# A change to a kernel

A Trainium2 kernel in raw Bass. Each change is traced through the code before it is run; then its result is given, and at the end why.

## The inputs

From the reference program:

~~~python
kernel_name = 'mk_prb_d1_jaxref_r4_9ba0bd'
~~~

The reference program's inputs, by name, type and shape:

~~~text
L0_attn_hidden_states: float32 [1, 2048, 512]
L0_attn_Wq: float32 [512, 384]
L0_attn_Wk: float32 [512, 384]
L0_attn_Wv: float32 [512, 768]
L0_attn_Wa: float32 [512, 6]
L0_attn_Wb: float32 [512, 6]
L0_attn_Wg: float32 [512, 768]
L0_attn_Wo: float32 [768, 512]
L0_attn_conv_wq: float32 [384, 4]
L0_attn_conv_wk: float32 [384, 4]
L0_attn_conv_wv: float32 [768, 4]
L0_attn_A_log: float32 [6]
L0_attn_dt_bias: float32 [6]
L0_attn_norm_weight: float32 [128]
L0_ffn_gate_cp: float32 [8134]
L0_ffn_up_cp: float32 [8134]
L0_ffn_down_cp: float32 [8134]
~~~

## The kernel

This version passes the check below. Parts that the changes do not touch are left out, as marked.

~~~python
import concourse.bass as bass
from concourse import mybir
from contextlib import ExitStack
import numpy as np
F32 = mybir.dt.float32
F16 = mybir.dt.float16
BF16 = mybir.dt.bfloat16
U8 = mybir.dt.uint8
ALU = mybir.AluOpType
ACT = mybir.ActivationFunctionType
T_ALL, D = 2048, 512
HB = D // 128
ST = 512
# ... lines 14 to 17 left out
NPAIR = NH // 2
# ... lines 19 to 26 left out
IB = INTER // 128
SUB = 32
NSUB = CH // SUB
NINST = NSUB * NCH * NH
W_SCALE = 64.0
# ... lines 32 to 34 left out
MID = 64
NW = 8
# ... lines 37 to 61 left out
def group_shapes(knot, start, powers, step):
# ... lines 63 to 66 left out
    for g in range(IB):
        for b in range(HB):
# ... lines 69 to 78 left out
            for e, j in enumerate(single):
                basis[j, b, g, b, 8 + e], sample[g, b, e] = 1.0, j
            turn[g, b] = high[0]
    basis = basis.reshape(128, HB, NP, 128).transpose(0, 2, 1, 3).reshape(128, NP * HB * 128) * W_SCALE
    hi = basis.astype(np.float16)
    tables = np.concatenate([sample.ravel(), ((sample - MID) * step).ravel(), turn.ravel()])
    return dict(basis_hi=hi, basis_lo=(basis - hi).astype(np.float16), tables=tables.astype(np.float32),
                gknot=np.ascontiguousarray(kn[member].transpose(1, 0, 2)).astype(np.float32).reshape(128, IB * HB),
# ... lines 87 to 102 left out
        self.at, self.n = at, 0
# ... lines 104 to 106 left out
def bank_uses():
# ... lines 108 to 114 left out
    order += [(i % 2, u) for i, u in enumerate(ring)] + [(2, ("sums",)), (4, ("ab",))]
# ... lines 116 to 143 left out
class Preparation:
    def __init__(self, nc, A, scr, P, sb, sem, stage, spline, split):
        self.nc, self.A, self.scr, self.P = nc, A, scr, P
# ... lines 147 to 150 left out
        def part(width):
# ... lines 152 to 154 left out
        self.ctrl = part(5 * n).rearrange("p (m k r) -> p m k r", m=3, k=5)
        self.co = part(6 * n).rearrange("p (k m a r) -> p k m a r", k=3, m=3, a=2)
        self.t1, self.t2 = (part(2 * n).rearrange("p (m a r) -> p m a r", m=3, a=2) for _ in range(2))
        self.frac = part(2 * NCR).rearrange("p (a r) -> p a r", a=2)
# ... lines 159 to 161 left out
        self.staged = [sem(f"staged{i}") for i in range(NSTG)]
        self.ab_in, self.small_in, self.hi_done, self.lo_done = sem("ab_in"), sem("small_in"), sem("hi_done"), sem("lo_done")
        self.const_made, self.padded, self.gathered = sem("const_made"), sem("padded"), sem("gathered")
        self.ctrl_in, self.sp_step, self.coef_out = sem("ctrl_in"), sem("sp_step"), sem("coef_out")
        self.nw_ready, self.nega_ready, self.coef_hi, self.coef_lo = (
            sem("nw_ready"), sem("nega_ready"), sem("coef_hi"), sem("coef_lo"))
        self.cleared = sem("cleared")
        self.pieces = [(A.Wk, 0, 0), (A.Wq, 0, KD)]
        self.pieces += [(A.Wg, 384 * i, 2 * KD + VD + 384 * i) for i in range(2)]
        self.pieces += [(A.Wv, 384 * i, 2 * KD + 384 * i) for i in range(2)]
    def parts(self, i):
        P = self.P
# ... lines 174 to 183 left out
    def load_piece(self, eng, i):
        if i >= NSTG:
            eng.wait_ge(self.lo_done, self.count(i - NSTG))
        if i < len(self.pieces):
            w, c0, _ = self.pieces[i]
            src = w.rearrange("(b p) n -> p b n", p=128)[:, :, c0:c0 + 384]
        else:
            h0 = 3 * (i - len(self.pieces))
            src = self.A.Wo.rearrange("(h p) n -> p h n", p=128)[:, h0:h0 + 3, :]
        eng.dma_start(self.parts(i)[0], src).then_inc(self.staged[i % NSTG], 16)
    def load_decay_weights(self, sp):
        sp.dma_start(self.ab_stage[:, :, 0:NH], self.A.Wa.rearrange("(b p) n -> p b n", p=128)).then_inc(self.ab_in, 16)
        sp.dma_start(self.ab_stage[:, :, NH:2 * NH], self.A.Wb.rearrange("(b p) n -> p b n", p=128)).then_inc(self.ab_in, 16)
    def load_small(self, sp):
        A, P, small_in = self.A, self.P, self.small_in
        sp.dma_start(P.dtb[:], A.dt_bias.partition_broadcast(128)).then_inc(small_in, 16)
        sp.dma_start(P.nega[:], A.A_log.partition_broadcast(128)).then_inc(small_in, 16)
        for b in range(NPAIR):
            for which, w in enumerate((A.cwk, A.cwq)):
                sp.dma_start(P.taps[:, NPAIR * which + b, :], w[128 * b:128 * b + 128, :]).then_inc(small_in, 16)
        sp.dma_start(P.taps[:, NQK:NBLK, :], A.cwv.rearrange("(b p) t -> p b t", p=128)).then_inc(small_in, 16)
        sp.dma_start(self.nw[:], A.nw.rearrange("(p a) -> p a", a=1)).then_inc(small_in, 16)
        sp.dma_start(self.frac[:, 0, :], A.frac).then_inc(small_in, 16)
    SMALL = 16 * (2 + 2 * NPAIR + 3)
    def pad_control_points(self, sp):
        A, scr, padded = self.A, self.scr, self.padded
        for m, cp in enumerate((A.gate_cp, A.up_cp, A.down_cp)):
# ... lines 211 to 215 left out
    def gather_control_points(self, sp):
        scr, runs = self.scr, self.A.runs
        sp.wait_ge(self.padded, 12 * 16)
        for c0, c1, j0 in runs:
            src = bass.AP(tensor=scr.pad.tensor, offset=scr.pad.offset + j0,
                          ap=[[NCP + 3, 3], [1, 5], [1, c1 - c0]])
            sp.dma_start(scr.ctrl[:, :, c0:c1], src, allow_slow_non_contiguous=c1 - c0 == 1).then_inc(self.gathered, 16)
# ... lines 223 to 225 left out
    def store_coefficients(self, sp):
        sp.wait_ge(self.coef_lo, 1)
        sp.dma_start(self.scr.rows.rearrange("(q i) n -> q (i n)", q=128), self.rows).then_inc(self.coef_out, 16)
        for a in range(2):
            for part in range(2):
                sp.dma_start(self.scr.coef[part, :, a, :].rearrange("k (q r) -> q k r", r=NCR),
                             self.dsp[:, part, 4 * a:4 * a + 4, :]).then_inc(self.coef_out, 16)
    COEF_OUT = 16 * (1 + 4)
    def decay_weights_high(self, act):
        act.wait_ge(self.ab_in, 32)
        self.nc.scalar.activation(self.P.wab_hi[:], self.ab_stage[:], ACT.Copy, scale=W_SCALE).then_inc(self.hi_done, 1)
    def piece_high(self, act, i):
        act.wait_ge(self.staged[i % NSTG], 16 * (i // NSTG + 1))
        src, hi, _ = self.parts(i)
        if i == len(self.pieces):
            act.wait_ge(self.small_in, self.SMALL)
            self.nc.scalar.activation(self.nw_s[:], self.nw[:], ACT.Copy, scale=W_SCALE).then_inc(self.nw_ready, 1)
            act.wait_ge(self.nw_ready, 1)
        scale = W_SCALE if i < len(self.pieces) else self.nw_s[:]
        self.nc.scalar.activation(hi, src, ACT.Copy, scale=scale).then_inc(self.hi_done, 1)
    def decay_rates(self, act):
        P = self.P
# ... lines 248 to 250 left out
        self.nc.scalar.activation(P.nega[:], P.nega[:], ACT.Copy, scale=-1.0).then_inc(self.nega_ready, 1)
    def decay_weights_low(self, dve):
        dve.wait_ge(self.hi_done, 3)
        self.nc.vector.scalar_tensor_tensor(out=self.P.wab_lo[:], in0=self.ab_stage[:], scalar=W_SCALE, in1=self.P.wab_hi[:],
                                            op0=ALU.mult, op1=ALU.subtract).then_inc(self.lo_done, 1)
    def piece_low(self, dve, i):
        dve.wait_ge(self.hi_done, self.count(i))
        src, hi, lo = self.parts(i)
        scale = W_SCALE if i < len(self.pieces) else self.nw_s[:]
        self.nc.vector.scalar_tensor_tensor(out=lo, in0=src, scalar=scale, in1=hi,
                                            op0=ALU.mult, op1=ALU.subtract).then_inc(self.lo_done, 1)
    def spline_coefficients(self, dve):
# ... lines 263 to 276 left out
        link(nc.vector.tensor_tensor(t1, p1, p2, ALU.subtract))
        link(nc.vector.tensor_tensor(t2, p3, p0, ALU.subtract))
        link(nc.vector.tensor_scalar(t2, t2, 0.5, None, ALU.mult))
        link(stt(out=c3, in0=t1, scalar=1.5, in1=t2, op0=ALU.mult, op1=ALU.add))
        link(nc.vector.tensor_tensor(t2, p2, p0, ALU.subtract))
# ... lines 282 to 297 left out
        nc.vector.tensor_scalar(hi, exact, W_SCALE, None, ALU.mult).then_inc(self.coef_hi, 1)
        dve.wait_ge(self.coef_hi, 1)
        stt(out=lo, in0=exact, scalar=W_SCALE, in1=hi, op0=ALU.mult, op1=ALU.subtract).then_inc(self.coef_lo, 1)
# ... lines 301 to 328 left out
def attend(nc, A, scr, P, nst=NST):
    uses, per = bank_uses()
    with ExitStack() as ctx:
        def sb(name, shape, dt=F32):
            return ctx.enter_context(nc.sbuf_tensor(name, shape, dt))
        def sem(name):
            return ctx.enter_context(nc.semaphore(name))
# ... lines 336 to 380 left out
        full = [sem(f"full{i}") for i in range(8)]
        done = [sem(f"done{i}") for i in range(8)]
        x_in, ln_step, ln_stats, ln_rstd, xn_ready = sem("x_in"), sem("ln_step"), sem("ln_stats"), sem("ln_rstd"), sem("xn_ready")
        xhi_ready, spilled = sem("xhi_ready"), sem("spilled")
        ab_ready, ab_exp, ab_ln, g_ready = sem("ab_ready"), sem("ab_exp"), sem("ab_ln"), sem("g_ready")
        dve_step, t32_step = sem("dve_step"), sem("t32_step")
        halo_used, raw_ready, cv_ready, silu_done, sq_ready = (
            sem("halo_used"), sem("raw_ready"), sem("cv_ready"), sem("silu_done"), sem("sq_ready"))
        dec_ready, nk_ready, ks_ready = sem("dec_ready"), sem("nk_ready"), sem("ks_ready")
        gm_ready, a_masked = sem("gm_ready"), sem("a_masked")
        taps_ready, tap_step, v_conv = sem("taps_ready"), sem("tap_step"), sem("v_conv")
        b_out, b_in, t_out, tt_out, tbd_in, w_in = (sem(n) for n in ("b_out", "b_in", "t_out", "tt_out", "tbd_in", "w_in"))
        ss_ready, t6_ready, rn_ready, og_ready, oghi_ready = (
            sem("ss_ready"), sem("t6_ready"), sem("rn_ready"), sem("og_ready"), sem("oghi_ready"))
        xr_in = [sem(f"xr_in{i}") for i in range(2)]
        y_out = [sem(f"y_out{i}") for i in range(2)]
        prep = Preparation(nc, A, scr, P, sb, sem,
# ... lines 398 to 400 left out
        late_full, late_done = sem("late_full"), sem("late_done")
# ... lines 402 to 405 left out
        x_v = A.x.rearrange("(s t p) d -> s p t d", t=NCH, p=128)
        y_v = scr.y.rearrange("(s t p) d -> s t p d", t=NCH, p=128)
        xr_v = A.x.rearrange("(s t p) d -> s t p d", t=NCH, p=128)
# ... lines 409 to 419 left out
        def _(pe):
# ... lines 421 to 425 left out
            def split_product(out, w_hi, w_lo, x_hi_, x_lo_, swap, first=True, last=True):
                todo = ((w_hi, x_hi_), (w_hi, x_lo_), (w_lo, x_hi_))
                for i, (w, xx) in enumerate(todo):
# ... lines 429 to 470 left out
            def token_sums(s):
# ... lines 472 to 474 left out
                for i, mask in enumerate((P.upto, P.after, P.ones)):
# ... lines 476 to 485 left out
            def chunk_scores(s, c):
# ... lines 487 to 492 left out
                for p, heads in enumerate(KQ_HEADS):
                    ps, f = claim(("KQ", c, p), s)
                    for k, h in enumerate(heads):
# ... lines 496 to 672 left out
        def _(dve):
# ... lines 674 to 680 left out
            def ln_moments(s):
# ... lines 682 to 686 left out
                link_ln(v.tensor_tensor(ln_d[:], stats[:, :, 1], stats[:, :, 4], ALU.subtract), 2)
# ... lines 688 to 693 left out
            def ln_apply(s):
                dve.wait_ge(ln_rstd, s.val(1, 1))
                for t in range(NCH):
                    v.tensor_scalar(xb[:, t, :], xb[:, t, :], mv[:, t, 0:1], rstd[:, t:t + 1],
                                    ALU.subtract, ALU.mult).then_inc(xn_ready, 1)
            def xn_parts(s, tiles):
                for t in tiles:
# ... lines 701 to 703 left out
                    v.tensor_tensor(x_lo[:, :, cols], ps[:].rearrange("p (b c) -> p b c", b=HB), x_hi[:, :, cols],
                                    ALU.subtract).then_inc(d, 1)
# ... lines 706 to 709 left out
            def decays(s):
# ... lines 711 to 714 left out
                link(v.scalar_tensor_tensor(out=z[:], in0=ab[:, :, 0:NH], scalar=1.0 / W_SCALE,
                                            in1=P.dtb[:].unsqueeze(1).broadcast_to([128, NCH, NH]), op0=ALU.mult, op1=ALU.add))
                link(v.tensor_scalar(nb[:], ab[:, :, NH:2 * NH], -1.0 / W_SCALE, None, ALU.mult))
# ... lines 718 to 725 left out
            def convolve(s, blocks):
                for i in range(TAPS):
                    for n in blocks:
# ... lines 729 to 732 left out
                        src = raw[:, n % 3, i:i + ST]
                        out = cv[:, n % 2, :]
                        w = P.taps[:, n, i:i + 1]
                        if i == 0:
                            ins = v.tensor_scalar(out, src, w, None, ALU.mult)
                        else:
                            dve.wait_ge(dve_step, last[n])
                            ins = v.scalar_tensor_tensor(out=out, in0=src, scalar=w, in1=out, op0=ALU.mult, op1=ALU.add)
# ... lines 741 to 757 left out
            def query_scales(s):
# ... lines 759 to 761 left out
                v.tensor_scalar(eq[:], ps[:, 0:NCHH], DK * EPS / W_SCALE ** 2, None, ALU.mult).then_inc(d, 1)
# ... lines 763 to 767 left out
            def scores(s, c):
                for hf in range(2):
                    ready(dve, ("D", c, hf), s)
                for p, heads in enumerate(KQ_HEADS):
# ... lines 772 to 774 left out
                    for k, h in enumerate(heads):
# ... lines 776 to 781 left out
            def invert_blocks(s):
# ... lines 783 to 793 left out
                half = SUB // 2
                done_to = [ones, ones]
                for j in range(SUB - 1):
                    n = SUB - 1 - j
                    todo = []
                    for k in range(2):
                        c0, c1 = half * k, min(half * (k + 1), j + 1)
                        if c0 < c1:
                            prod = tmp[:, half * half * k:half * half * k + n * (c1 - c0)]
# ... lines 803 to 808 left out
                    for k, c0, c1, prod in todo:
                        dve.wait_ge(t32_step, done_to[k])
                        rest = tv[:, j + 1:SUB, c0:c1]
                        done_to[k] = step(v.tensor_tensor(rest, rest, prod, ALU.subtract))
# ... lines 813 to 819 left out
            def solve(s):
                dve.wait_ge(v_conv, s.val(NV, NV - 1))
                for k in range(NCH + 3):
# ... lines 823 to 829 left out
                    if 0 <= c < NCH:
                        filled(dve, ("Y", c), s)
                        ps, d = out_of(("Y", c))
                        v.tensor_tensor(T1[:, c % 2, :, :], Tbd[0:64, NH * c:NH * c + NH, 0:64], heads64(ps, 0),
                                        ALU.subtract).then_inc(d, 1)
                        for hf in range(2):
# ... lines 836 to 838 left out
                            v.tensor_tensor(ws, ws, heads3(ps), ALU.subtract).then_inc(d, 1)
                    c = k - 3
                    if 0 <= c < NCH:
# ... lines 842 to 846 left out
                        v.tensor_tensor(w, w, heads64(ps, 0), ALU.subtract).then_inc(d, 1)
# ... lines 848 to 873 left out
            def mean_squares(s, c):
                dve.wait_ge(ss_ready, s.val(NCH, c + 1))
                v.scalar_tensor_tensor(out=t6[:, c % 2, :], in0=ss[:, c % 2, :], scalar=1.0 / (DV * W_SCALE ** 2),
# ... lines 877 to 884 left out
            def og_part(s, c):
                for hf in range(2):
# ... lines 887 to 889 left out
                    v.tensor_tensor(og_lo[:, hs, :], heads3(ps), og_hi[:, hs, :], ALU.subtract).then_inc(d, 1)
            def residual(s, c):
# ... lines 892 to 898 left out
                v.scalar_tensor_tensor(out=xr[:, c % 2, :], in0=ps[:], scalar=W_SCALE ** -2, in1=xr[:, c % 2, :],
# ... lines 900 to 982 left out
        def _(act):
            sc = nc.scalar
            def xn_high(s, tiles):
                if not s.first() and tiles[0] == 0:
                    act.wait_ge(spilled, s.val(32, 0))
                for t in tiles:
                    filled(act, ("ln", t), s)
                    ps, _ = out_of(("ln", t))
                    sc.activation(x_hi[:, :, CH * t:CH * t + CH], ps[:].rearrange("p (b c) -> p b c", b=HB),
                                  ACT.Copy).then_inc(xhi_ready, 1)
            def decays(s):
                act.wait_ge(ab_ready, s.val(1, 1))
                sc.activation(e1[:], az[:], ACT.Exp, scale=-1.0).then_inc(ab_exp, 1)
                sc.activation(eb[:], nb[:], ACT.Exp).then_inc(ab_exp, 1)
                act.wait_ge(ab_exp, s.val(2, 1))
                sc.activation(ln1[:], e1[:], ACT.Ln, bias=P.ones[:, 0:1]).then_inc(ab_ln, 1)
            def gates(s, c, h):
# ... lines 1000 to 1004 left out
                sc.activation(gate[:, c, 384 * h:384 * h + 384], ps[:, 0:384], ACT.Silu, scale=1.0 / W_SCALE).then_inc(d, 1)
            def raw_out(s, n):
# ... lines 1007 to 1015 left out
                sc.activation(raw[:, n % 3, TAPS - 1:], ps[:], ACT.Copy, scale=1.0 / W_SCALE).then_inc(d, 1)
            def v_taps(s, n):
# ... lines 1018 to 1027 left out
                for t in range(TAPS):
                    dst = cv[:, n % 2, :] if t == 0 else tap_products[i % 2][:, t - 1, :]
                    ins = sc.activation(dst, raw[:, n % 3, t:t + ST], ACT.Copy, scale=P.taps[:, n, t:t + 1])
                ins.then_inc(taps_ready, 1)
            def v_tokens(s, n):
# ... lines 1033 to 1037 left out
                for c in range(NCH):
                    ins = sc.activation(V[:, c, n, :], ps[:, 128 * c:128 * c + 128], ACT.Copy, scale=nk[:, ch(c, n):ch(c, n) + 1])
                ins.then_inc(d, 1)
            def silu(s, n):
# ... lines 1042 to 1049 left out
                sc.activation(dst, cv[:, n % 2, :], ACT.Silu).then_inc(silu_done, 1)
            def decay_exps(s):
                ready(act, ("sums",), s)
                tot = sums[:, 2 * NCHH:3 * NCHH].rearrange("p (c b r) -> p c b r", c=NCH, r=2)
                sc.activation(gam[:], sums[:, 0:NCHH], ACT.Exp).then_inc(dec_ready, 1)
                sc.activation(suf[:], sums[:, NCHH:2 * NCHH], ACT.Exp).then_inc(dec_ready, 1)
                for r in range(2):
                    rows = slice(DK * r, DK * r + DK)
                    sc.activation(gC[rows, :, :], tot[rows, :, :, r], ACT.Exp).then_inc(dec_ready, 1)
            def pair_exps(s, c):
                if c:
                    ready(act, ("KQ", c - 1, len(KQ_HEADS) - 1), s)
                for hf in range(2):
# ... lines 1063 to 1065 left out
                    sc.activation(E[:, hf:NH:2, :], ps[:, 0:HALF].rearrange("p (h c) -> p h c", h=3), ACT.Exp).then_inc(d, 1)
            def local(s):
# ... lines 1068 to 1097 left out
                for c in range(NCH):
# ... lines 1099 to 1102 left out
                    sc.activation(X2s[:, c % 2, :, :], ps[:, 0:64 * NH].rearrange("p (h c) -> p h c", h=NH), ACT.Copy).then_inc(d, 1)
            def q_state(s, c):
                for hf in range(2):
# ... lines 1106 to 1108 left out
                    for h in range(hf, NH, 2):
                        ins = sc.activation(O[:, c % 2, h, :], ps[:, 128 * (h // 2):128 * (h // 2) + 128], ACT.Copy,
                                            scale=gam[:, ch(c, h):ch(c, h) + 1])
                    ins.then_inc(d, 1)
            def updates(s, c):
                for hf in range(2):
# ... lines 1115 to 1117 left out
                    sc.activation(U[:, hf:NH:2, :], ps[:, 0:HALF].rearrange("p (h d) -> p h d", h=3), ACT.Copy).then_inc(d, 1)
            def squares(s, c):
                if c:
                    act.wait_ge(ss_ready, s.val(NCH, c))
                for h in range(NH):
                    if h < 2:
                        ready(act, ("AU", c, h), s)
                    ins = sc.activation(junk[:, h, :], O[:, c % 2, h, :], ACT.Square, accum_out=ss[:, c % 2, h:h + 1])
                ins.then_inc(ss_ready, 1)
            def og_high(s, c):
                for hf in range(2):
# ... lines 1129 to 1131 left out
                    sc.activation(og_hi[:, hf:NH:2, :], ps[:, 0:HALF].rearrange("p (h c) -> p h c", h=3),
                                  ACT.Copy).then_inc(oghi_ready, 1)
# ... lines 1134 to 1169 left out
        def _(pool):
            g_ = nc.gpsimd
            def ln_scale(s):
                pool.wait_ge(ln_stats, s.val(1, 1))
                g_.tensor_tensor(out=rstd[:], in0=mv[:, :, 1], in1=P.mhalf[:, 0:NCH], op=ALU.pow).then_inc(ln_rstd, 1)
# ... lines 1175 to 1179 left out
            def norm_scale(s, c):
                pool.wait_ge(t6_ready, s.val(NCH, c + 1))
                g_.tensor_tensor(out=rn[:, c % 2, :], in0=t6[:, c % 2, :], in1=P.mhalf[:, 0:NH], op=ALU.pow).then_inc(rn_ready, 1)
            def halo(s, n):
                ready(pool, ("blk", n), s)
                g_.tensor_tensor(out=raw[:, n % 3, 0:TAPS - 1], in0=P.halo[:, n, :], in1=P.zeros[:], op=ALU.add).then_inc(halo_used, 1)
                pool.wait_ge(halo_used, s.val(NBLK, n + 1))
                g_.tensor_tensor(out=P.halo[:, n, :], in0=raw[:, n % 3, ST:ST + TAPS - 1], in1=P.zeros[:], op=ALU.add).then_inc(raw_ready, 1)
            def add_taps(s, n):
# ... lines 1189 to 1191 left out
                g_.tensor_tensor(out=c, in0=c, in1=tp[:, 0, :], op=ALU.add).then_inc(tap_step, 1)
                g_.tensor_tensor(out=tp[:, 1, :], in0=tp[:, 1, :], in1=tp[:, 2, :], op=ALU.add).then_inc(tap_step, 1)
                pool.wait_ge(tap_step, s.val(2 * NV, 2 * i + 2))
                g_.tensor_tensor(out=c, in0=c, in1=tp[:, 1, :], op=ALU.add).then_inc(v_conv, 1)
            def square(s, n):
                pool.wait_ge(silu_done, s.val(NBLK, n + 1))
                src = kq[:, n % NPAIR, n // NPAIR, :]
                g_.tensor_tensor(out=square_of(n), in0=src, in1=src, op=ALU.mult).then_inc(sq_ready, 1)
            def masked_g(s, c):
                if c:
                    filled(pool, ("D", c - 1, 1), s)
                g_.tensor_tensor(out=gm[:], in0=P.upto[:].unsqueeze(1).broadcast_to([128, NH, CH]),
                                 in1=g[:, c, :].unsqueeze(2).broadcast_to([128, NH, CH]), op=ALU.mult).then_inc(gm_ready, 1)
            def mask_weights(s, c):
                ready(pool, ("KQ", c, len(KQ_HEADS) - 1), s)
                a = BA[:, 1, NH * c:NH * c + NH, :]
                g_.tensor_tensor(out=a, in0=a, in1=P.upto[:].unsqueeze(1).broadcast_to([128, NH, CH]),
                                 op=ALU.mult).then_inc(a_masked, 1)
            def local(s):
# ... lines 1211 to 1219 left out
                g_.tensor_tensor(out=nk[:], in0=sums[:, 3 * NCHH:4 * NCHH], in1=P.phalf[:, 0:NCHH],
# ... lines 1221 to 1239 left out
            g_.memset(Tbd[:], 0.0)
            g_.memset(W[:], 0.0).then_inc(prep.cleared, 1)
            with pool.Fori(0, nst - 1) as r:
# ... lines 1243 to 1249 left out
                g_.memset(W[:], 0.0)
# ... lines 1251 to 1326 left out
def feed(nc, A, scr, nst=NST):
    with ExitStack() as ctx:
        def sb(name, shape, dt=F32):
            return ctx.enter_context(nc.sbuf_tensor(name, shape, dt))
        def sem(name):
            return ctx.enter_context(nc.semaphore(name))
        GC = NCOL // IB
        NG = IB * HB
        b_hi = sb("b_hi", [128, NP, HB, 128], F16)
        b_lo = sb("b_lo", [128, NP, HB, 128], F16)
        c_hi = sb("c_hi", [128, 2, IB, 128], F16)
        c_lo = sb("c_lo", [128, 2, IB, 128], F16)
# ... lines 1339 to 1343 left out
        it = sb("it", [128, 2, IB, ST], F16)
# ... lines 1345 to 1347 left out
        def part(width):
            nonlocal used
            used += width
            return room[:, used - width:used]
        cg = part(IB * ROW)
        cf = part(2 * NG * NF).rearrange("p (m c f) -> p m c f", m=2, f=NF)
        early = part(2 * NG * NW).rearrange("p (m c e) -> p m c e", m=2, e=NW)
        tables = part(NG * (2 * NW + 1))
        gknot = part(NG)
        past = part(NG * NW // 4).bitcast(U8).rearrange("p (c e) -> p c e", e=NW)
        before = part(NG * NW // 4).bitcast(U8).rearrange("p (c e) -> p c e", e=NW)
        cubic = cg.rearrange("p (c m a k) -> p c m a k", m=3, a=2, k=4)
        sample, offset = (tables[:, NG * NW * i:NG * NW * (i + 1)].rearrange("p (c e) -> p c e", e=NW) for i in range(2))
        turn = tables[:, 2 * NG * NW:]
        sg = sb("sg", [128, 2, ST])
        hh = sb("hh", [128, 2, ST])
        yr = sb("yr", [128, 2, D])
        wt = sb("wt", [128, 2, GC])
        later_in = sb("later_in", [128, NCOL // 4], mybir.dt.uint32)
        later = later_in[:].bitcast(U8).rearrange("p (i c) -> p i c", c=GC)
        member = sb("member", [128, IB], mybir.dt.uint32)
        ident = sb("fident", [128, 128])
        pow_in = sb("pow_in", [12, 128])
        coef = dw[0:12].rearrange("p i a d -> p (i a d)").rearrange("p (a i c) -> p a i c", a=2, c=GC)
        powers = sb("powers", [12, 128], F16)
        pg = [ctx.enter_context(nc.psum_tensor(f"pg{i}", [128, 512], F32)) for i in range(2)]
        pu = [ctx.enter_context(nc.psum_tensor(f"pu{i}", [128, 512], F32)) for i in range(2)]
        pf = [ctx.enter_context(nc.psum_tensor(f"pf{i}", [128, 512], F32)) for i in range(2)]
        pd = [ctx.enter_context(nc.psum_tensor(f"pd{i}", [128, 512], F32)) for i in range(2)]
        const_in, member_in, tables_in = sem("const_in"), sem("member_in"), sem("tables_in")
        basis_in = [sem(f"basis_in{k}") for k in range(4)]
        x_in, y_in, y_out = sem("fx_in"), [sem(f"y_in{i}") for i in range(2)], [sem(f"out{i}") for i in range(2)]
        coef_in = [sem(f"coef_in{k}") for k in range(4)]
        poly_made, first_copied, picked, w_hi_made, w_made = (
            sem("poly_made"), sem("first_copied"), sem("picked"), sem("w_hi_made"), sem("w_made"))
# ... lines 1383 to 1389 stand in the diff
        down_made, down_read = sem("down_made"), sem("down_read")
        powers_ready = sem("powers_ready")
        block = ctx.enter_context(nc.Block())
        y_v = scr.y.rearrange("(s t p) d -> s t p d", t=NCH, p=128)
        o_v = A.out.rearrange("(n p) d -> n p d", p=128)
        HORNER = 6
        EARLY_STEPS = 2 * (1 + HORNER) + HORNER
# ... lines 1397 to 1407 stand in the diff
        def by_block(t):
            return t.rearrange("p (o b) -> p b o", b=IB)
        def at_samples(out, m, a, ops, k, link):
            c = [cubic[:, :, m, a, n:n + 1].broadcast_to([128, NG, NW]) for n in range(4)]
            link(ops.tensor_tensor(out, c[3] if k == 0 else out, offset, ALU.mult))
            link(ops.tensor_tensor(out, out, c[2 - k], ALU.add))
        @block.sync
        def _(sp):
            def load_coef(k):
                cols, blocks = slice(NCOL // 4 * k, NCOL // 4 * (k + 1)), slice(IB // 4 * k, IB // 4 * (k + 1))
                for row, part in ((0, 0), (4, 0), (8, 1)):
                    sp.dma_start(coef[row:row + 4, :, blocks, :].rearrange("k a i c -> k a (i c)"),
                                 scr.coef[part, :, :, cols]).then_inc(coef_in[k], 16)
                words = slice(NCOL // 16 * k, NCOL // 16 * (k + 1))
                sp.dma_start(later_in[:, words], A.later[:, words]).then_inc(coef_in[k], 16)
            def load_x(s):
                if not s.first():
                    sp.wait_ge(feat_made, s.val(NP, 0))
                sp.dma_start(x_hi[:].rearrange("p b c -> p (b c)"), scr.xh[s.idx()]).then_inc(x_in, 16)
                sp.dma_start(x_lo[:].rearrange("p b c -> p (b c)"), scr.xl[s.idx()]).then_inc(x_in, 16)
            def store(s):
                for t in range(NCH):
                    sp.wait_ge(down_read, s.val(NCH, t + 1))
                    sp.dma_start(o_v[s.val(NCH, t)], yr[:, t % 2, :]).then_inc(y_out[t % 2], 16)
            load_coef(0)
            load_x(At(None, 0))
            for k in range(1, 4):
                load_coef(k)
            load_x(At(None, 1))
            sp.wait_ge(w_made, IB)
            for k in range(4):
                bs = slice(IB // 4 * k, IB // 4 * (k + 1))
                sp.dma_start(scr.down.rearrange("(b p) n -> p b n", p=128)[:, bs, :],
                             dn[:, bs].rearrange("p b a n -> p b (a n)")).then_inc(down_stored, 16)
            load_x(At(None, 2))
            store(At(None, 0))
            with sp.Fori(0, nst - 3) as r:
                load_x(At(r, 3))
                store(At(r, 1))
            store(At(None, nst - 2))
            store(At(None, nst - 1))
            for i in range(2):
                sp.wait_ge(y_out[i], 16 * NCH // 2 * nst)
        @block.gpsimd
        def _(pool):
            g_ = nc.gpsimd
            def load_y(s, t):
                if not (s.first() and t < 2):
                    pool.wait_ge(y_out[t % 2], s.val(16 * NCH // 2, 16 * (t // 2)))
                pool.dma_start(yr[:, t % 2, :], y_v[s.idx(), t]).then_inc(y_in[t % 2], 16)
            def gather(out, g, src, arrived):
                pool.indirect_dma_start(out, None, src, bass.IndirectOffsetOnAxis(ap=member[:, g:g + 1], axis=0)
                                        ).then_inc(arrived, 16)
            pool.wait_ge(member_in, 16)
            for g in range(IB):
                gather(cg[:, ROW * g:ROW * (g + 1)], g, scr.rows, cubics_in)
            g_.memset(ident[:], 0.0).then_inc(ident_made, 1)
            pool.wait_ge(ident_made, 1)
            g_.affine_select(out=ident[:], in_=ident[:], compare_op=ALU.not_equal, fill=1.0, base=0,
                             pattern=[[-1, 128]], channel_multiplier=1).then_inc(ident_made, 1)
            pool.wait_ge(tables_in, 32)
            pool.wait_ge(cubics_in, 16 * IB)
            step = 0
            def link(ins):
                nonlocal step
                step += 1
                ins.then_inc(early_step, 1)
                pool.wait_ge(early_step, step)
            for m in range(2):
                link(g_.tensor_copy(cf[:, m, :, 0:4], cubic[:, :, m, 0, :]))
                for k in range(3):
                    at_samples(early[:, m], m, 0, g_, k, link)
# ... lines 1480 to 1485 stand in the diff
            for t in range(NCH):
                load_y(At(None, 0), t)
            with pool.Fori(0, nst - 2) as r:
                for t in range(NCH):
                    load_y(At(r, 1), t)
            for t in range(NCH):
                load_y(At(None, nst - 1), t)
        @block.tensor
        def _(pe):
            def polynomial(q):
                if q % 4 == 0:
                    pe.wait_ge(coef_in[q // 4], 64)
                if q >= 2:
                    pe.wait_ge(picked, q - 1)
                for a, ps in enumerate((pg, pu)):
                    ins = nc.tensor.matmul(ps[q % 2][:], powers[:], coef[:, a, q, :], start=True, stop=True)
                ins.then_inc(poly_made, 1)
            def features(s, k):
                if not (s.first() and k < 2):
                    pe.wait_ge(feat_ready, s.val(NP, k - 1))
                if s.first() and k % 2 == 0:
                    pe.wait_ge(basis_in[k // 2], 32)
                ps = pf[k % 2]
                for hb in range(HB):
                    f_h, f_l = b_hi[:, k, hb, :], b_lo[:, k, hb, :]
                    nc.tensor.matmul(ps[:], f_h, x_hi[:, hb, :], start=hb == 0, stop=False)
                    nc.tensor.matmul(ps[:], f_h, x_lo[:, hb, :], start=False, stop=False)
                    ins = nc.tensor.matmul(ps[:], f_l, x_hi[:, hb, :], start=False, stop=hb == HB - 1)
# ... lines 1514 to 1520 stand in the diff
                    ins = nc.tensor.transpose(pd[n % 2][:, 128 * k:128 * k + 128],
                                              flat[:, 128 * (k0 + k):128 * (k0 + k + 1)], ident[:])
                ins.then_inc(turned_made, 1)
            def gate_up(s, i, m):
                ps, made, read = ((pg[i % 2], gate_made, sg_ready), (pu[i % 2], up_made, h_ready))[m]
# ... lines 1526 to 1533 stand in the diff
                nc.tensor.matmul(ps[:], c_lo[:, m, i, :], f[:, i, :], start=False, stop=True).then_inc(made, 1)
            def down(s, t):
                if not (s.first() and t < 2):
                    pe.wait_ge(down_read, s.val(NCH, t - 1))
                ps, tok = pd[t % 2], slice(CH * t, CH * t + CH)
                for i in range(IB):
                    if t == 0 and i in (0, IB - 2, IB - 1):
                        pe.wait_ge(it_ready, s.val(IB, max(i + 1, IB - 2)))
                    nc.tensor.matmul(ps[:], it_hi[:, i, tok], dw[:, i, 0, :], start=i == 0, stop=False)
                    nc.tensor.matmul(ps[:], it_hi[:, i, tok], dw[:, i, 1, :], start=False, stop=False)
                    ins = nc.tensor.matmul(ps[:], it_lo[:, i, tok], dw[:, i, 0, :], start=False, stop=i == IB - 1)
                ins.then_inc(down_made, 1)
            def groups(s, following):
                if following is not None:
                    pe.wait_ge(x_in, following.val(32, 32))
                for k in range(NP):
                    for i in (2 * k, 2 * k + 1):
                        gate_up(s, i, 0)
                        gate_up(s, i, 1)
                    if following is not None:
                        features(following, k)
            s0 = At(None, 0)
            pe.wait_ge(powers_ready, 1)
            for q in range(4):
                polynomial(q)
            pe.wait_ge(x_in, 32)
            for k in range(NP):
                features(s0, k)
                for q in (2 * k + 4, 2 * k + 5):
                    if q < IB:
                        polynomial(q)
            pe.wait_ge(ident_made, 2)
            pe.wait_ge(early_step, EARLY_STEPS)
            pe.wait_ge(single_step, SINGLE_STEPS)
            for n in range(TURNS):
                turn_coefficients(n)
            pe.wait_ge(picked, IB)
            groups(s0, At(None, 1))
            pe.wait_ge(down_in, 16 * IB)
            for t in range(NCH):
                down(s0, t)
            with pe.Fori(0, nst - 2) as r:
                groups(At(r, 1), At(r, 2))
                for t in range(NCH):
                    down(At(r, 1), t)
            last = At(None, nst - 1)
            groups(last, None)
            for t in range(NCH):
                down(last, t)
        @block.scalar
        def _(act):
# ... lines 1585 to 1598 stand in the diff
                    act.wait_ge(w_made, q - 1)
                sc.activation(wt[:, q % 2, :], pg[q % 2][:], ACT.Copy).then_inc(first_copied, 1)
            def weight_hi(q):
                act.wait_ge(picked, q + 1)
                sc.activation(down_block(0, q), by_block(wt[:, q % 2, :]), ACT.Copy).then_inc(w_hi_made, 1)
            def feature_hi(s, k):
                act.wait_ge(feat_made, s.val(NP, k + 1))
                if not s.first():
                    act.wait_ge(up_made, s.val(IB, 2 * k + 2 - IB))
                sc.activation(f[LOW, 2 * k, :], pf[k % 2][LOW, :], ACT.Copy, scale=1.0 / W_SCALE).then_inc(feat_hi, 1)
# ... lines 1609 to 1617 stand in the diff
                    act.wait_ge(h_ready, s.val(IB, i - 1))
                sc.activation(sg[:, i % 2, :], pg[i % 2][:], ACT.Silu, scale=1.0 / W_SCALE).then_inc(sg_ready, 1)
            def inter_hi(s, i):
                act.wait_ge(h_ready, s.val(IB, i + 1))
                sc.activation(it_hi[:, i, :], hh[:, i % 2, :], ACT.Copy).then_inc(hi_ready, 1)
            def groups(s, following):
                for k in range(NP):
                    for i in (2 * k, 2 * k + 1):
                        gated(s, i)
                        if i >= 1:
                            inter_hi(s, i - 1)
                    if following is not None and k >= 1:
                        feature_hi(following, k - 1)
                inter_hi(s, IB - 1)
                if following is not None:
                    feature_hi(following, NP - 1)
            def make(q):
                if q < IB:
                    first_cubic(q)
                if 1 <= q <= IB:
                    weight_hi(q - 1)
            s0 = At(None, 0)
# ... lines 1640 to 1645 stand in the diff
            feature_hi(s0, NP - 1)
            for n in range(TURNS):
                turned_high(n)
            groups(s0, At(None, 1))
            with act.Fori(0, nst - 2) as r:
                groups(At(r, 1), At(r, 2))
            groups(At(None, nst - 1), None)
        @block.vector
        def _(dve):
            v = nc.vector
            def pick(q):
                dve.wait_ge(first_copied, q + 1)
                if q % 4 == 0:
                    dve.wait_ge(coef_in[q // 4], 64)
                v.copy_predicated(wt[:, q % 2, :], later[:, q, :], pu[q % 2][:]).then_inc(picked, 1)
            def weight_lo(q):
                dve.wait_ge(w_hi_made, q + 1)
                v.tensor_tensor(down_block(1, q), by_block(wt[:, q % 2, :]), down_block(0, q), ALU.subtract).then_inc(w_made, 1)
            def feature_lo(s, k):
                dve.wait_ge(feat_hi, s.val(2 * NP, 2 * k + 1))
                v.scalar_tensor_tensor(out=f[HIGH, 2 * k, :], in0=pf[k % 2][LOW, :], scalar=1.0 / W_SCALE,
                                       in1=f[LOW, 2 * k, :], op0=ALU.mult, op1=ALU.subtract).then_inc(feat_lo, 1)
                dve.wait_ge(feat_hi, s.val(2 * NP, 2 * k + 2))
                v.scalar_tensor_tensor(out=f[LOW, 2 * k + 1, :], in0=pf[k % 2][HIGH, :], scalar=1.0 / W_SCALE,
                                       in1=f[HIGH, 2 * k + 1, :], op0=ALU.mult, op1=ALU.subtract).then_inc(feat_ready, 1)
            step = 0
            def link(ins):
                nonlocal step
                step += 1
                ins.then_inc(single_step, 1)
                dve.wait_ge(single_step, step)
            def sample_masks():
                dve.wait_ge(tables_in, 32)
                wide = gknot.unsqueeze(2).broadcast_to([128, NG, NW])
                link(v.tensor_tensor(before, wide, sample, ALU.is_gt))
                link(v.tensor_tensor(past, wide, turn.unsqueeze(2).broadcast_to([128, NG, NW]), ALU.is_gt))
            def next_cubic(m):
                link(v.tensor_copy(cf[:, m, :, 4:8], cubic[:, :, m, 1, :]))
                link(v.copy_predicated(cf[:, m, :, 4:8], past[:, :, 0:4], cubic[:, :, m, 0, :]))
            def first_samples(m):
# ... lines 1686 to 1697 stand in the diff
                if not (s.first() and i < 2):
                    dve.wait_ge(it_ready, s.val(IB, i - 1))
                v.tensor_tensor(hh[:, i % 2, :], sg[:, i % 2, :], pu[i % 2][:], ALU.mult).then_inc(h_ready, 1)
            def inter_lo(s, i):
                dve.wait_ge(hi_ready, s.val(IB, i + 1))
                v.tensor_tensor(it_lo[:, i, :], hh[:, i % 2, :], it_hi[:, i, :], ALU.subtract).then_inc(it_ready, 1)
            def finish(s, t):
                dve.wait_ge(down_made, s.val(NCH, t + 1))
                dve.wait_ge(y_in[t % 2], s.val(16 * NCH // 2, 16 * (t // 2 + 1)))
                v.scalar_tensor_tensor(out=yr[:, t % 2, :], in0=pd[t % 2][:], scalar=W_SCALE ** -2, in1=yr[:, t % 2, :],
                                       op0=ALU.mult, op1=ALU.add).then_inc(down_read, 1)
            def groups(s, following):
                for k in range(NP):
                    for i in (2 * k, 2 * k + 1):
                        product(s, i)
                        if i >= 1:
                            inter_lo(s, i - 1)
                    if following is not None and k >= 1:
                        feature_lo(following, k - 1)
                inter_lo(s, IB - 1)
                if following is not None:
                    feature_lo(following, NP - 1)
            def finish_all(s):
                for t in range(NCH):
                    finish(s, t)
            def make(q):
                if q < IB:
                    pick(q)
                if 1 <= q <= IB:
                    weight_lo(q - 1)
            s0 = At(None, 0)
            dve.wait_ge(const_in, 16)
            v.tensor_copy(powers[:], pow_in[:]).then_inc(powers_ready, 1)
            for k in range(NP):
                make(2 * k)
# ... lines 1733 to 1748 left out
            for n in range(TURNS):
# ... lines 1750 to 1757 left out
class Arrays:
    def __init__(self, aps, out, runs):
# ... lines 1760 to 1766 left out
        self.basis_hi, self.basis_lo, self.tables, self.gknot, self.member = (
            aps[n] for n in ("basis_hi", "basis_lo", "tables", "gknot", "member"))
# ... lines 1769 to 1784 left out
        self.ident, self.ones, self.after, self.upto, self.level32 = (
            sb(n, [128, 128]) for n in ("ident", "ones", "after", "upto", "level32"))
        self.pair = sb("pair", [128, 2])
        self.mhalf, self.phalf = sb("mhalf", [128, NCH * NH]), sb("phalf", [128, NCH * NH])
        self.S, self.halo, self.zeros = (
            sb("S", [128, NPAIR, DV]), sb("halo", [128, NBLK, TAPS - 1]), sb("zeros", [128, TAPS - 1]))
def build(nc, A, nst=NST):
# ... lines 1792 to 1794 left out
    with ExitStack() as ctx:
        def sb(name, shape, dt=F32):
            return ctx.enter_context(nc.sbuf_tensor(name, shape, dt))
        P = Persistent(sb)
        attend(nc, A, scr, P, nst)
    feed(nc, A, scr, nst)
# ... lines 1801 to 1817 left out
~~~

## The check

Each version is built for the chip and then run in the instruction-level simulator with its race detector on. The run must end, and the outputs must be finite and agree with the reference within bounds. A version can fail by a data race, a semaphore race, a deadlock, NaN or inf, wrong values, a read of memory that it has not written, or a refusal by the build. The simulator fills memory that was never written with NaN and refuses most reads of bytes that still belong to an earlier tile.

## Change 1, to the kernel above

~~~diff
--- before.py
+++ after.py
@@ -1383,7 +1383,7 @@
         down_stored, down_in = sem("down_stored"), sem("down_in")
         cubics_in, early_step, single_step, turned_made, ident_made = (
             sem("cubics_in"), sem("early_step"), sem("single_step"), sem("turned_made"), sem("ident_made"))
-        turned_hi, turned_lo = sem("turned_hi"), sem("turned_lo")
+        turned_hi, turned_lo, hi_copied, lo_copied = sem("turned_hi"), sem("turned_lo"), sem("hi_copied"), sem("lo_copied")
         feat_made, feat_hi, feat_lo, feat_ready = sem("feat_made"), sem("feat_hi"), sem("feat_lo"), sem("feat_ready")
         gate_made, up_made, sg_ready, h_ready, hi_ready, it_ready = (
             sem("gate_made"), sem("up_made"), sem("sg_ready"), sem("h_ready"), sem("hi_ready"), sem("it_ready"))
@@ -1397,11 +1397,11 @@
         SINGLE_STEPS = 2 + 2 * 3 + HORNER
         TURNS = 2 * NP // 4
         LOW, HIGH = slice(0, 64), slice(64, 128)
-        COPIES = [(e, half) for e, own in enumerate((LOW, HIGH)) for half in (own, HIGH if e == 0 else LOW)]
+        HALVES = ((LOW, HIGH), (HIGH, LOW))
         def turned(part, n, e, half):
-            m, k0 = n % 2, 4 * (n // 2)
-            return (part[half, m, 2 * k0 + e:2 * k0 + 8:2, :],
-                    pd[n % 2][(LOW, HIGH)[e], :].rearrange("p (k r) -> p k r", r=128))
+            return part[half, n % 2, 8 * (n // 2) + e:8 * (n // 2) + 8:2, :]
+        def turned_from(n, e):
+            return pd[n % 2][HALVES[e][0], :].rearrange("p (k r) -> p k r", r=128)
         PN = GC // IB
         def down_block(part, i):
             return dn[:, :, part, PN * i:PN * i + PN]
@@ -1480,6 +1480,11 @@
             for k in range(3):
                 at_samples(cf[:, 1, :, 8:NF], 1, 1, g_, k, link)
             assert step == EARLY_STEPS
+            for n in range(TURNS):
+                for e, (own, other) in enumerate(HALVES):
+                    pool.wait_ge(turned_lo, 2 * n + e + 1)
+                    g_.tensor_copy(turned(c_lo, n, e, other), turned(c_lo, n, e, own)).then_inc(lo_copied, 1)
+            pool.wait_ge(lo_copied, 2 * TURNS)
             pool.wait_ge(down_stored, 4 * 16)
             for g in range(IB):
                 gather(dw[:, g].rearrange("p a n -> p (a n)"), g, scr.down, down_in)
@@ -1514,7 +1519,7 @@
                 ins.then_inc(feat_made, 1)
             def turn_coefficients(n):
                 if n >= 2:
-                    pe.wait_ge(turned_lo, 4 * (n - 1))
+                    pe.wait_ge(turned_lo, 2 * (n - 1))
                 m, k0 = n % 2, 4 * (n // 2)
                 flat = cf[:, m].rearrange("p c f -> p (c f)")
                 for k in range(4):
@@ -1526,8 +1531,8 @@
                 if not (s.first() and i < 2):
                     pe.wait_ge(read, s.val(IB, i - 1))
                 if s.first() and i % 8 == 0 and m == 0:
-                    pe.wait_ge(turned_hi, 8 * (i // 8 + 1))
-                    pe.wait_ge(turned_lo, 8 * (i // 8 + 1))
+                    pe.wait_ge(hi_copied, 4 * (i // 8 + 1))
+                    pe.wait_ge(lo_copied, 4 * (i // 8 + 1))
                 if m == 0 and i % 2 == 0:
                     pe.wait_ge(feat_ready, s.val(NP, i // 2 + 1))
                 nc.tensor.matmul(ps[:], c_hi[:, m, i, :], f[:, i, :], start=True, stop=False)
@@ -1585,14 +1590,12 @@
             sc = nc.scalar
             act.dma_start(member[:], A.member).then_inc(member_in, 16)
             act.dma_start(pow_in[:], A.powers).then_inc(const_in, 16)
-            for k in range(4):
+            def load_functions(k):
                 cols = slice(2 * HB * 128 * k, 2 * HB * 128 * (k + 1))
                 for functions, src in ((b_hi, A.basis_hi), (b_lo, A.basis_lo)):
                     act.dma_start(functions[:, 2 * k:2 * k + 2].rearrange("p k b f -> p (k b f)"), src[:, cols]
                                   ).then_inc(basis_in[k], 16)
-                if k == 1:
-                    act.dma_start(tables, A.tables.partition_broadcast(128)).then_inc(tables_in, 16)
-                    act.dma_start(gknot, A.gknot).then_inc(tables_in, 16)
+            load_functions(0)
             def first_cubic(q):
                 act.wait_ge(poly_made, q + 1)
                 if q >= 2:
@@ -1609,9 +1612,11 @@
                 sc.activation(f[HIGH, 2 * k + 1, :], pf[k % 2][HIGH, :], ACT.Copy, scale=1.0 / W_SCALE).then_inc(feat_hi, 1)
             def turned_high(n):
                 act.wait_ge(turned_made, n + 1)
-                for e, half in COPIES:
-                    out, src = turned(c_hi, n, e, half)
-                    sc.activation(out, src, ACT.Copy, scale=W_SCALE).then_inc(turned_hi, 1)
+                for e, (own, other) in enumerate(HALVES):
+                    sc.activation(turned(c_hi, n, e, own), turned_from(n, e), ACT.Copy, scale=W_SCALE).then_inc(turned_hi, 1)
+                for e, (own, other) in enumerate(HALVES):
+                    act.wait_ge(turned_hi, 2 * n + e + 1)
+                    sc.activation(turned(c_hi, n, e, other), turned(c_hi, n, e, own), ACT.Copy).then_inc(hi_copied, 1)
             def gated(s, i):
                 act.wait_ge(gate_made, s.val(IB, i + 1))
                 if not (s.first() and i < 2):
@@ -1640,6 +1645,11 @@
             for k in range(NP):
                 make(2 * k)
                 make(2 * k + 1)
+                if k == 0:
+                    act.dma_start(tables, A.tables.partition_broadcast(128)).then_inc(tables_in, 16)
+                    act.dma_start(gknot, A.gknot).then_inc(tables_in, 16)
+                if k < 3:
+                    load_functions(k + 1)
                 if k >= 1:
                     feature_hi(s0, k - 1)
             make(IB)
@@ -1686,12 +1696,10 @@
                 dve.wait_ge(early_step, (1 + HORNER, EARLY_STEPS)[m])
                 link(v.copy_predicated(cf[:, m, :, 8:NF], before, early[:, m]))
             def turned_low(n):
-                for e, half in COPIES:
-                    own = COPIES[2 * e][1]
-                    out, src = turned(c_lo, n, e, half)
-                    dve.wait_ge(turned_hi, 4 * n + 2 * e + 2)
-                    v.scalar_tensor_tensor(out=out, in0=src, scalar=W_SCALE, in1=turned(c_hi, n, e, own)[0],
-                                           op0=ALU.mult, op1=ALU.subtract).then_inc(turned_lo, 1)
+                for e, (own, other) in enumerate(HALVES):
+                    dve.wait_ge(turned_hi, 2 * n + e + 1)
+                    v.scalar_tensor_tensor(out=turned(c_lo, n, e, own), in0=turned_from(n, e), scalar=W_SCALE,
+                                           in1=turned(c_hi, n, e, own), op0=ALU.mult, op1=ALU.subtract).then_inc(turned_lo, 1)
             def product(s, i):
                 dve.wait_ge(sg_ready, s.val(IB, i + 1))
                 dve.wait_ge(up_made, s.val(IB, i + 1))
~~~

### Trace

1. Hunks in order.
- 1383: adds the semaphores `hi_copied` and `lo_copied`.
- 1397: replaces `COPIES` by `HALVES`. `turned` now returns only the SBUF view, and `turned_from` returns the `pd` view.
- 1480 (Pool): adds copies of `c_lo` between partition halves, with waits on `turned_lo` and `lo_copied`.
- 1514 and 1526 (PE): the wait in `turn_coefficients` drops from 4*(n-1) to 2*(n-1). `gate_up` waits on the two copy semaphores at 4*(i//8+1).
- 1585 and 1640 (ACT): the `tables` and `gknot` DMAs and the basis DMAs after functions 0 move into the `make` loop.
- 1609 (ACT): two PSUM reads per turn, then two SBUF copies into the other half.
- 1686 (DVE): two subtractions per turn instead of four.

2. Constants. The basis is loaded as `2*k:2*k+2` for k in 0..3, and `make` covers 2k and 2k+1, so NP = 8 and IB = 16. Hence TURNS = 2*8//4 = 4. `turned_hi`, `turned_lo`, `hi_copied` and `lo_copied` each end at 8.

3. Do the new views equal the old ones? The old block index ran from 2*k0+e to 2*k0+8 with k0 = 4*(n//2), which is 8*(n//2)+e to 8*(n//2)+8, step 2. For n=0, e=0 this gives blocks 0,2,4,6 with m=0. For n=3, e=1 it gives 9,11,13,15 with m=1. The old source was `(LOW, HIGH)[e]`, the same as `HALVES[e][0]`. Shapes are [64, 4, 128] on both sides. The other half was HIGH for e=0 and LOW for e=1, as now.

4. Values. The old code computed each half from PSUM with the same scale. Now `turned(c_hi, n, e, other)` is a Copy of fp16 into fp16 at scale 1, and Pool's `tensor_copy` does the same for `c_lo`. ScalarE and Pool compute in fp32, which holds every fp16 value, so both halves match. W_SCALE is applied once, in the own half.

5. ACT chain, n=0. Two PSUM reads take `turned_hi` to 1 and 2. The e=0 copy waits for 1 and reads `c_hi[LOW]`; the e=1 copy waits for 2 and reads `c_hi[HIGH]`. For n=3 the waits are 7 and 8. Each same-engine read-after-write has its own semaphore wait, as needed on a pipelined engine.

6. DVE chain. `dve.wait_ge(turned_hi, 2 * n + e + 1)`: n=0, e=0 needs 1, after which `pd[0][LOW]` and `c_hi[LOW]` are read. ACT may meanwhile read `pd[0][HIGH]`. Is that a bank conflict? LOW is quadrants 0 and 1, HIGH is 2 and 3; the Trainium skill's PSUM page says accesses to different quadrants of one bank do not collide. For e=1 the wait is 2n+2, after both ACT reads of `pd`, and ACT's later copies touch SBUF only. No same-quadrant overlap is left.

7. Can ACT's copies overlap DVE's reads of `c_hi`? The e=0 copy writes HIGH of even blocks and the e=1 copy writes LOW of odd blocks. DVE reads LOW of even blocks and HIGH of odd blocks. The bytes are disjoint. The old code already let ACT write `c_hi[LOW]` odd blocks while DVE read `c_hi[LOW]` even blocks, so interleaving as such was accepted by the check.

8. Pool copies of `c_lo`. n=0, e=0 waits `turned_lo` >= 1, reads LOW of even blocks and writes HIGH of even blocks. DVE may at that time write HIGH of odd blocks for e=1, which is disjoint by column. For n=1, e=1 the wait is 4, DVE's fourth increment. DVE alone increments `turned_lo`, so each value names one writer.

9. Is a Pool copy from partitions 64-127 to 0-63 legal? Both operands are SBUF, start at 0 or 64, span 64 partitions and step one row in dim 0. The GPSIMD page assigns each core 16 partitions for ordinary compute, yet warns of a Pool instruction reading partitions that a different core wrote. The producer here is DVE, waited on by semaphore, and no Pool copy reads what another Pool copy wrote. The Trainium skill does not say that input and output starts must agree on Pool. This stays the least documented access.

10. PE reuse of `pd`. n=2 writes `pd[0]` after `turned_lo` >= 2. The second increment follows a DVE wait for `turned_hi` >= 2, so both ACT reads and both DVE reads of turn 0 have ended. n=3 waits 4 and covers turn 1 the same way. The lower number matches the halved count.

11. `gate_up` at i=0 waits `hi_copied` >= 4 and `lo_copied` >= 4: turns 0 and 1, blocks 0-7, m=0 and m=1. At i=8 it waits 8: turns 2 and 3. Are the own halves covered although their semaphores are no longer waited on? The fourth ACT copy stands behind `turned_hi` >= 4 and the fourth Pool copy behind `turned_lo` >= 4, so yes, transitively. The waits sit in m=0, and m=1 follows on the same queue.

12. First `down` writes `pd[0]` after `gate_up` passed `lo_copied` >= 8, hence after `turned_lo` = 8 and every read of `pd`. The earlier removal of direct waits on `turned_lo` loses nothing here.

13. Deadlock through Pool? Pool now blocks on `turned_lo` before gathering into `dw`. PE's turns need `ident_made` 2 and `early_step` = EARLY_STEPS, both given by Pool before the new loop, plus DVE's `single_step`. Turns need neither `lo_copied` nor `down_in`. `gate_up` needs `lo_copied`, which Pool gives before waiting on `down_stored`. `load_y` comes later, and only `finish` needs it. No cycle.

14. Moved ACT DMAs. Before the loop there are `member`, `pow_in` and functions 0. At k=0 ACT runs `first_cubic(0)`, `first_cubic(1)` and `weight_hi(0)`, needing `poly_made` 2 and `picked` 1. PE reaches those with `powers_ready` and `coef_in[0]` only. Then `tables`, `gknot` and functions 1 are issued. PE's `features(s0, 2)` waits `basis_in[1]`, already issued by then. At k=1, `make(3)` needs `poly_made` 4 and functions 2 follows. At k=2, `make(5)` needs `poly_made` 6, which PE makes after `features(s0, 0)`, and functions 3 follows. PE asks for `basis_in[3]` at k=6. ACT issues each load before its own `feature_hi` wait in that pass, so no load waits for itself.

15. `sample_masks` waits `tables_in` 32, and its call lies in lines left out, after `make(2*k)`. Even at k=0 right after `pick(0)`, ACT needs only `picked` >= 1 to reach the `tables` DMA. That placement cannot hang; Pool's wait comes after `cubics_in` gathers that need only `member_in`.

16. Memory of `tables`. The definition of `room` is left out; it may share bytes with `it`. `it` is first written by `inter_hi(s0, 0)`, behind `gate_made`, behind all four turns. The turns require all `early_step` and `single_step` increments, so readers of `tables` have finished, and those readers waited for the DMAs. Later loading shortens that margin without removing the order.

17. Semaphores grow by two; the printed part of `feed` declares some fifty against 256, and no new SBUF is taken. `turned_lo` and the copy semaphores are used outside the `Fori` bodies only, with fixed values.

18. Weighing: every count was halved consistently, and each copied half has a producer wait and a consumer wait. The riskiest new access is Pool's `c_lo` copy across partition halves, closed for ordering by `pool.wait_ge(turned_lo, 2 * n + e + 1)` and `pe.wait_ge(lo_copied, 4 * (i // 8 + 1))`. The remaining doubt is its operand legality and the lines left out. The forecast is a pass.

Verdict before the run: it passes the check (chance of passing: 89 in 100).

### Result

The version passed the check.

## Why change 1 passed

A near version failed with a data race:

~~~text
RaceCondition: Serialization hazard (Pool instruction with Q7 core 0 reading SBUF partitions 64-79 then Pool instruction with Q7 core 4 reading SBUF partitions 64-79): the earlier instruction is Pool instruction #328 and engine Pool is only synchronized with Pool instructions through #320 when the current instruction issues; two Q7 cores both reading, or both writing, the same 16 SBUF partitions at the same time can corrupt data and hang the Pool engine (seen on trn2 hardware). Make the Pool engine wait for the earlier instruction's completion before it issues the current one.
Earlier instruction:
[cut]
~~~

From that version to this one:

~~~diff
--- before.py
+++ after.py
@@ -1485,4 +1485,5 @@
                     pool.wait_ge(turned_lo, 2 * n + e + 1)
                     g_.tensor_copy(turned(c_lo, n, e, other), turned(c_lo, n, e, own)).then_inc(lo_copied, 1)
+            pool.wait_ge(lo_copied, 2 * TURNS)
             pool.wait_ge(down_stored, 4 * 16)
             for g in range(IB):
@@ -1590,12 +1591,10 @@
             act.dma_start(member[:], A.member).then_inc(member_in, 16)
             act.dma_start(pow_in[:], A.powers).then_inc(const_in, 16)
-            for k in range(4):
+            def load_functions(k):
                 cols = slice(2 * HB * 128 * k, 2 * HB * 128 * (k + 1))
                 for functions, src in ((b_hi, A.basis_hi), (b_lo, A.basis_lo)):
                     act.dma_start(functions[:, 2 * k:2 * k + 2].rearrange("p k b f -> p (k b f)"), src[:, cols]
                                   ).then_inc(basis_in[k], 16)
-                if k == 1:
-                    act.dma_start(tables, A.tables.partition_broadcast(128)).then_inc(tables_in, 16)
-                    act.dma_start(gknot, A.gknot).then_inc(tables_in, 16)
+            load_functions(0)
             def first_cubic(q):
                 act.wait_ge(poly_made, q + 1)
@@ -1647,4 +1646,9 @@
                 make(2 * k)
                 make(2 * k + 1)
+                if k == 0:
+                    act.dma_start(tables, A.tables.partition_broadcast(128)).then_inc(tables_in, 16)
+                    act.dma_start(gknot, A.gknot).then_inc(tables_in, 16)
+                if k < 3:
+                    load_functions(k + 1)
                 if k >= 1:
                     feature_hi(s0, k - 1)
~~~

The easiest place to break is the end of Pool's new loop. For e = 1, `g_.tensor_copy(turned(c_lo, n, e, other), turned(c_lo, n, e, own))` reads an operand that starts at partition 64. Q7 cores are counted from the operand's start, so core 0 reads partitions 64-79. The later `gather(dw[:, g]...)` passes `member[:, g:g+1]`, which starts at partition 0 and has 128 partitions, so there core 4 reads 64-79.

The near version lacked `pool.wait_ge(lo_copied, 2 * TURNS)`, and its message names exactly these two roles. The last copy (#328) and the first `dw` gather are the likely pair; the message cuts the operands. The distance from #320 to #328 is 8, which fits 4 turns times 2 copies with no wait on their completion. `pool.wait_ge(down_stored, 4 * 16)` concerns other work and orders no Pool copy.

The deciding rule comes from the message: two cores reading, or both writing, the same 16 partitions at once can corrupt data and hang Pool. It does not matter that the bytes differ. In this version the wait for all 8 increments ends the copies first. Between the copies no such wait is needed: core c always reads block 16c or 64+16c, and writes the opposite one, so each block keeps one core.

On a chip. No chip run of this version is shown, and a pass in the simulator leaves that open.

The trace in hindsight. The forecast was right. Step 18 picked the right access, the Pool `c_lo` copy, but gave producer and PE waits as what closes it. Step 9 checked operand legality and stale data, but never compared which core reads partitions 64-79 in the copy and in the gather. Step 13 passed over `pool.wait_ge(lo_copied, 2 * TURNS)`, the line that mattered.

One count is off: step 17, "some fifty" semaphores in the printed `feed`; the printed lines after the change give 45. The conclusion against 256 stands.

The pass settles, for the checker, step 9's doubt about differing input and output starts. Steps 15 and 16 rested partly on left-out lines: the call of `sample_masks` and the definition of `room`.

To carry over. When a Pool compute instruction is added whose operand starts at a partition other than 0, compare, for reads and for writes, which Q7 core serves each 16-partition block there and in the neighbouring Pool instructions, indirect DMA offsets included. Where the cores differ, look for a Pool wait that covers the earlier instruction's completion, or an explicit drain, even when the bytes are unrelated.
